# A change to a kernel

A Trainium2 kernel in raw Bass. Each change is traced through the code before it is run; then its result is given, and at the end why.

## The inputs

From the reference program:

~~~python
kernel_name = 'mk_decoder_preln_d2_seqx_r8_1dfb91'
~~~

The reference program's inputs, by name, type and shape:

~~~text
x: float32 [8, 128, 128]
ctx_1024: float32 [8, 128, 128]
mask_Bx1xSxS2_ik1: int32 [8, 1, 128, 128]
L0_attn_W_in: float32 [128, 128]
L0_attn_W_val: float32 [128, 128]
L0_attn_W_q: float32 [128, 128]
L0_attn_W_mix: float32 [4, 128]
L0_attn_W_rout: float32 [128, 128]
L0_attn_W_up: float32 [128, 128]
L0_attn_W_gate: float32 [128, 128]
L0_attn_W_down: float32 [128, 128]
L0_attn_logit_decay: float32 [4, 32]
L0_attn_initial_state: float32 [4, 32]
L0_xattn_Wq: float32 [128, 128]
L0_xattn_bq: float32 [128]
L0_xattn_Wk: float32 [128, 128]
L0_xattn_bk: float32 [128]
L0_xattn_Wv: float32 [128, 128]
L0_xattn_bv: float32 [128]
L0_xattn_Wo: float32 [128, 128]
L0_xattn_bo: float32 [128]
L0_ffn_router_w: float32 [16, 128]
L0_ffn_bias: float32 [16]
L0_ffn_gate_w: float32 [16, 128, 128]
L0_ffn_up_w: float32 [16, 128, 128]
L0_ffn_down_w: float32 [16, 128, 128]
L0_ffn_sh_gate_w: float32 [128, 256]
L0_ffn_sh_up_w: float32 [128, 256]
L0_ffn_sh_down_w: float32 [256, 128]
L1_attn_lt_w_in: float32 [384, 128]
L1_attn_lt_b_in: float32 [384]
L1_attn_lt_w_out: float32 [128, 128]
L1_attn_lt_b_out: float32 [128]
L1_attn_st_w_in: float32 [384, 128]
L1_attn_st_b_in: float32 [384]
L1_attn_st_w_out: float32 [128, 128]
L1_attn_st_b_out: float32 [128]
L1_attn_protos: float32 [8, 128]
L1_attn_fus_w: float32 [128, 256]
L1_attn_fus_b: float32 [128]
L1_ffn_centroids: float32 [8, 128]
L1_ffn_W1: float32 [8, 128, 512]
L1_ffn_b1: float32 [8, 512]
L1_ffn_W2: float32 [8, 512, 128]
L1_ffn_b2: float32 [8, 128]
~~~

## The kernel

This version passes the check below. Parts that the changes do not touch are left out, as marked.

~~~python
from contextlib import ExitStack
import concourse.bass as bass
from concourse import mybir
F32 = mybir.dt.float32
F16 = mybir.dt.float16
BF16 = mybir.dt.bfloat16
I32 = mybir.dt.int32
ALU = mybir.AluOpType
ACT = mybir.ActivationFunctionType
X = mybir.AxisListType.X
B, S, D = 8, 128, 128
H, HD = 16, 8
G, J = 4, 4
SLOT = 32
SPLIT_ROWS = 24
BITS = 6
# ... lines 17 to 21 left out
E0, E0ALL = 16, 18
E1, FC1 = 8, 4
HALF = 4
DEPTH = 3
# ... lines 26 to 33 left out
def program(nc, A, out):
    ctx = ExitStack()
    with ctx:
        def sb(name, shape, dt=F32):
            return ctx.enter_context(nc.sbuf_tensor(name, shape, dt))
        def pb(name, cols):
            return ctx.enter_context(nc.psum_tensor(name, [128, cols], F32))
        def sem(name):
            return ctx.enter_context(nc.semaphore(name))
        x_all = sb("x_all", [128, B, D])
# ... lines 44 to 51 left out
        ident = sb("ident", [128, 128])
# ... lines 53 to 68 left out
        b2_sb = sb("b2_sb", [E1, D])
# ... lines 70 to 91 left out
        probs = sb("probs", [128, 2, 2, 1024])
# ... lines 93 to 123 left out
        ranked = sb("ranked", [128, B, E0 + PAD])
        left = sb("left", [128, B, E0 + PAD])
        top8 = sb("top8", [128, B, 8])
        picked = sb("picked", [128, B, E0])
        wsum = sb("wsum", [128, B])
        comb = sb("comb", [128, E0ALL, B])
        ranked1 = sb("ranked1", [128, B, E1 + PAD])
# ... lines 131 to 137 stand in the diff
                            for name, dt in (("w0", F32), ("w0_hi", F16), ("w0_lo", F16)))
        silu_h = sb("silu_h", [128, DEPTH, 512])
        gated = sb("gated", [128, DEPTH, 512])
        gated_hi = sb("gated_hi", [128, DEPTH, 512], F16)
        gated_lo = sb("gated_lo", [128, DEPTH, 512], F16)
        w1, w1_hi, w1_lo = ([sb(f"{name}_{slot}", [128, width], dt) for slot in range(2)]
                            for name, width, dt in (("w1", 2 * 512 + FC1, F32), ("w1_hi", 2 * 512, F16),
                                                    ("w1_lo", 2 * 512, F16)))
        w1.append(wg[:, :])
# ... lines 147 to 152 stand in the diff
        PARTED = (bk7[:, 0:256], bk6[:, 256:512])
        TURNED = (bk5[:, 0:256], bk5[:, 256:512])
        bank_a, bank_b = sc[0][:, 0:512], sc[0][:, 512:1024]
        bank_c, bank_d = sc[1][:, 0:512], sc[1][:, 512:1024]
        GATE = (bank_a, bank_b, bk6[:, :])
        UP = (bank_c, bank_d, bk7[:, :])
        WEIGHTED = bk6[:, 0:256]
        own = lambda s, at: v_pad[:, s, :, :].rearrange("p g (i c) -> p (g i) c", c=48)[:, :, at:2 * HD:2]
        ld_wa, ld_wb, ld_const, ld_ident = (sem(n) for n in ("ld_wa", "ld_wb", "ld_const", "ld_ident"))
        ld_x = [sem("ld_x_a"), sem("ld_x_b")]
        ld_ctx_t, ld_ctx, ld_mask = ([sem(f"{n}_{k}") for k in "ab"] for n in ("ld_ctx_t", "ld_ctx", "ld_mask"))
        wait_held, wait_held_p = sem("wait_held"), sem("wait_held_p")
        ld_w0 = [sem("ld_w0a"), sem("ld_w0b"), sem("ld_w0c")]
        ld_w1 = [sem("ld_w1a"), sem("ld_w1b")]
        stored = sem("stored")
        ready, made = sem("ready"), sem("made")
        ln_stats, ln_step, xn_done, xnT_ps, xnT_sb, x_done, x_end = (
            sem(n) for n in ("ln_stats", "ln_step", "xn_done", "xnT_ps", "xnT_sb", "x_done", "x_end"))
        (a_mix_ps, a_mix, a_mixT, a_sub, a_exp, a_proj, a_sig, a_silu, a_upd, a_scan, a_upg, a_qs, a_rs, a_read,
         a_out) = (
            sem("a_" + n) for n in ("mix_ps", "mix", "mixT", "sub", "exp", "proj", "sig", "silu", "upd", "scan",
                                    "upg", "qs", "rs", "read", "out"))
        qk_ps, v_ps, rope_m, rope_rd, qkv_sb, v_sb = (
            sem(n) for n in ("qk_ps", "v_ps", "rope_m", "rope_rd", "qkv_sb", "v_sb"))
        u_hi, u_lo, u_stack_ps, u_qkT, u_s, u_max, u_mhi, u_m, u_qm_ps, u_qmT = (
            sem("u_" + n) for n in ("hi", "lo", "stack_ps", "qkT", "s", "max", "mhi", "m", "qm_ps", "qmT"))
        u_st, u_exp, u_vpad, u_av, u_avs, u_rsum, u_norm = (
            sem("u_" + n) for n in ("st", "exp", "vpad", "av", "avs", "rsum", "norm"))
        u_moved = [sem("u_moved_a"), sem("u_moved_b")]
        u_parted, u_turned = sem("u_parted"), sem("u_turned")
        o_ps = sem("o_ps")
        (d_seg_ps, d_onehot, d_bits_m, d_bits, d_cnt_ps, d_long, d_short_ps, d_lx, d_short, d_shT_ps,
         d_shT, e_mask, e_q, e_any) = (
            sem(n) for n in ("d_seg_ps", "d_onehot", "d_bits_m", "d_bits", "d_cnt_ps", "d_long",
                             "d_short_ps", "d_lx", "d_short", "d_shT_ps", "d_shT", "e_mask", "e_q", "e_any"))
        r_ps, r_low, r_exp, r_gates, gT_ps, gT_sb, b2_ps, chained = (
            sem(n) for n in ("r_ps", "r_low", "r_exp", "r_gates", "gT_ps", "gT_sb", "b2_ps", "chained"))
# ... lines 190 to 195 stand in the diff
        XT_B, XT_C, XT_D, XT_F = 2, 6, 8, 12
        LN_B, LN_C, LN_D, LN_F = 2, 6, 8, 16
        X_HI = {LN_C: 0, LN_F: 2}
        XN_OF = {LN_C: XN_C, LN_F: XN_F}
        XT_OF = {LN_C: XT_C, LN_F: XT_F}
        ROUTED = {LN_C: 0, LN_F: 2}
        UNITS_D = 8
# ... lines 203 to 207 left out
        def long(j):
            return Pair("long", j, UNITS_D + 4 * j, j)
        def segment(j):
            return Pair("segment", j, UNITS_D + 2 + 4 * j, None)
        def given(j):
            return Pair("given", j, UNITS_D + 2 * B + 2 * j, B // 2 + j)
        def slot_of(p):
            return 2 if p.kind == "given" and p.i % 2 == 0 else 0
        def place(n):
# ... lines 217 to 222 stand in the diff
            return (n % 2, n // 2) if n < 4 else (n // 2, n % 2)
        def slot_c(e):
            return e % DEPTH if e else DEPTH
        def slot_f(e):
            return e % 2 if e else 2
        def rows_of(p):
            return bk6[:, 256:512] if p.kind == "long" and p.i == 0 else bk5[:, 0:256]
# ... lines 230 to 250 left out
        def attention_de(stage):
            n = B // 2
            order = [pair(j) for j in range(n) for pair in (long, segment)] + [given(j) for j in range(n)]
            count = len(order)
# ... lines 255 to 267 left out
        def _(sp):
            for h in range(2):
                half = slice(HALF * h, HALF * (h + 1))
                sp.dma_start(x_all[:, half, :], A["x"][half].rearrange("b s d -> s b d")).then_inc(ld_x[h], 16)
            sp.dma_start(wa[:, :], A["wa"]).then_inc(ld_wa, 16)
            sp.dma_start(decay_in[:, :], A["decay"]).then_inc(ld_wa, 16)
            sp.dma_start(bias_in[:, :], A["bias"].partition_broadcast(2)).then_inc(ld_const, 16)
            sp.dma_start(small[:, :], A["small"]).then_inc(ld_const, 16)
            sp.dma_start(wb[:, :], A["wb"]).then_inc(ld_wb, 16)
            sp.dma_start(rope[:, :], A["rope"]).then_inc(ld_wb, 16)
            sp.dma_start(wd[:, :], A["wd"]).then_inc(ld_wb, 16)
            sp.dma_start(lt_bo[:, :], A["lt_bo"]).then_inc(ld_wb, 16)
            sp.dma_start(r_w[:, :], A["r_w"]).then_inc(ld_wb, 16)
            sp.dma_start(r_bias[:, :], A["r_bias"].partition_broadcast(128)).then_inc(ld_wb, 16)
            sp.dma_start(b2_sb[:, :], A["b2"]).then_inc(ld_wb, 16)
            for e in range(DEPTH):
                sp.dma_start(w0[slot_c(e)][:, :], A["w0"][e]).then_inc(ld_w0[e], 16)
            for i in range(B // 2):
                if i >= 2:
                    sp.wait_ge(v_ps, 2 * i - 2)
                sp.dma_start(ctxT[:, i % 2, :, :], A["ctx_t"][i]).then_inc(ld_ctx_t[i % 2], 16)
            def move_weighted(n):
                s = n % 2
                sp.wait_ge(u_avs, n + 1)
                if n >= 2:
                    sp.wait_ge(u_norm, n - 1)
                for half in range(2):
                    sp.dma_start(num_sum[64 * half:64 * half + 64, s, :, :], weighted_sb[:, s, half, :])\
# ... lines 296 to 307 stand in the diff
            load_pair(0)
            load_pair(1)
            for e in range(2):
                sp.dma_start(w1[slot_f(e)][:, :], A["w1"][e]).then_inc(ld_w1[e], 16)
            for n in range(UNITS_D, given(0).n):
                move_weighted(n)
            for i in range(2, B // 2):
                sp.wait_ge(u_vpad, given(i - 2).n + 2)
                sp.wait_ge(e_any, 3 * (i - 2) + 1)
                load_pair(i)
            sp.wait_ge(f_wlo, 1)
            sp.dma_start(w1[0][:, :], A["w1"][2]).then_inc(ld_w1[0], 16)
            def load_w1(e, slot):
                sp.wait_ge(f_wlo, e - 1)
                sp.wait_ge(f_gelu, 8 * e - 8)
# ... lines 323 to 327 left out
            sp.wait_ge(f_wlo, E1 - 2)
            sp.wait_ge(f_gelu, 8 * E1 - 16)
            sp.dma_start(w1[1][:, :], A["w1"][E1 - 1]).then_inc(ld_w1[1], 16)
            sp.wait_ge(f_acc, 2 * E1)
            sp.dma_start(out.rearrange("b s d -> s b d"), x_all[:, :, :]).then_inc(stored, 16)
            sp.wait_ge(stored, 16)
        @block.gpsimd
        def _(pool):
            def rsqrt(group, count, at=0):
# ... lines 337 to 339 left out
                pool.tensor_scalar(var, mv[:, at:at + count, 1], EPS, None, ALU.add).then_inc(ln_step, 1)
                pool.wait_ge(ln_step, LN_STEPS * group + 1)
                pool.tensor_tensor(rstd[:, at:at + count], var, minus_half[:, 0:count], ALU.pow).then_inc(ln_step, 1)
# ... lines 343 to 366 left out
            def weights_low(e, slot):
                pool.wait_ge(c_whi, e + 1)
                pool.tensor_tensor(w0_lo[slot][:, :], w0[slot][:, :], w0_hi[slot][:, :], ALU.subtract)\
                    .then_inc(c_wlo, 1)
# ... lines 371 to 377 left out
            def copy_values(p, s):
# ... lines 379 to 384 left out
                else:
                    pool.wait_ge(qkv_sb, n + 1 - UNITS_D)
# ... lines 387 to 390 left out
            def split_high(p, s):
# ... lines 392 to 402 left out
                else:
                    pool.wait_ge(qkv_sb, n + 1 - UNITS_D)
# ... lines 405 to 454 left out
            def gated_low(n, k):
                pool.wait_ge(c_ghi, n + 1)
                pool.tensor_tensor(gated_lo[:, k % DEPTH, :], gated[:, k % DEPTH, :], gated_hi[:, k % DEPTH, :],
                                   ALU.subtract).then_inc(c_glo, 1)
# ... lines 459 to 483 left out
        def _(act):
            def evac_xT(dst, src, count):
                act.wait_ge(xnT_ps, count)
                act.activation(dst, src, ACT.Copy).then_inc(xnT_sb, 1)
            def evac_parts(ffn, h):
                t, bank = slice(h * 512, (h + 1) * 512), (bk6 if ffn == LN_F and h else bk5)[:, :]
                evac_xT(xnT_all[:, t], bank, XT_OF[ffn] + h + 1)
                act.activation(xT_hi[:, t], bank, ACT.Copy).then_inc(x_hi, 1)
            act.dma_start(ident[:, :], A["ident"]).then_inc(ld_ident, 16)
# ... lines 493 to 498 left out
            for h in range(2):
                act.wait_ge(a_proj, h + 1)
                act.activation(wg[:, h * 512:(h + 1) * 512], (bank_a, bank_b)[h], ACT.Sigmoid).then_inc(a_sig, 1)
# ... lines 502 to 509 left out
            def weights_high(e, count, slot):
                act.wait_ge(ld_w0[slot % DEPTH], 16 * count)
                if not (isinstance(e, int) and e <= DEPTH):
                    act.wait_ge(c_y, 2 * e - 4 if not isinstance(e, int) else
                                1 + max(n for n in range(2 * E0ALL) if place(n)[0] == e - DEPTH))
                act.activation(w0_hi[slot][:, :], w0[slot][:, :], ACT.Copy).then_inc(c_whi, 1)
            def weights1_high(e, count, slot):
                act.wait_ge(ld_w1[slot % 2], 16 * count)
                if not (isinstance(e, int) and e <= 2):
                    act.wait_ge(f_y, 2 * e - 2)
                act.activation(w1_hi[slot][:, :], w1[slot][:, 0:1024], ACT.Copy).then_inc(f_whi, 1)
            def exp(n, half):
                act.wait_ge(u_st, 2 * n + 2 - half)
                act.activation(probs[:, n % 2, half, :], sc[half][:, :], ACT.Exp, scale=HD ** -0.5).then_inc(u_exp, 1)
            def values_in(r, s):
# ... lines 525 to 527 left out
                act.activation(qkv[:, s, 2 * D:], bk6[:, 384:512], ACT.Copy).then_inc(v_sb, 1)
            def inputs(r, s):
                act.wait_ge(u_vpad, r.n - 1 + s)
                act.wait_ge(qk_ps, r.n + s + 1)
                act.activation(qkv[:, s, :], bk5[:, 0:384], ACT.Copy).then_inc(qkv_sb, 1)
            def stacks(n, s):
                act.wait_ge(u_stack_ps, n + 1)
                act.activation(qkT[:, n % 3, :, :].rearrange("p a b -> p (a b)"), bk7h, ACT.Copy).then_inc(u_qkT, 1)
# ... lines 536 to 605 left out
            def silu(n, k):
                act.wait_ge(c_gu, n + 1)
                act.activation(silu_h[:, k % DEPTH, :], GATE[k % DEPTH], ACT.Silu).then_inc(c_silu, 1)
            def gated_high(n, k):
                act.wait_ge(c_act, n + 1)
                act.activation(gated_hi[:, k % DEPTH, :], gated[:, k % DEPTH, :], ACT.Copy).then_inc(c_ghi, 1)
            silu(0, 0)
            silu(1, 1)
            gated_high(0, 0)
            silu(2, 2)
            gated_high(1, 1)
            evac_parts(LN_C, 1)
            gated_high(2, 2)
            silu(3, 3)
# ... lines 620 to 629 stand in the diff
                        weights_high(DEPTH * p + k // 2 + 1, p + 1 + (k // 2 + 1) // DEPTH, (k // 2 + 1) % DEPTH)
                    gated_high(2 * DEPTH * p + k, k)
            for k in range(2 * DEPTH):
                silu(2 * E0ALL - 2 * DEPTH + k, k)
# ... lines 634 to 639 stand in the diff
                for fc in range(FC1):
                    act.wait_ge(f_h, 4 * n + fc + 1)
                    act.activation(hid[:, k % 2, fc, :], (bank_a, bank_b, bank_c, bank_d)[fc], ACT.Gelu,
                                   bias=w1[slot][:, 1024 + fc:1025 + fc]).then_inc(f_gelu, 1)
            def hidden_high(n, k):
                for fc in range(2, FC1):
                    act.wait_ge(f_gelu, 4 * n + fc + 1)
                    act.activation(hid_hi[:, k % 2, fc, :], hid[:, k % 2, fc, :], ACT.Copy).then_inc(f_hi_a, 1)
# ... lines 648 to 651 left out
            hidden_high(1, 1)
            weights1_high(2, 2, 0)
            router_exp(LN_F, 1)
            for k in range(2, 4):
                gelu(k, k)
                hidden_high(k, k)
            for h in range(2):
                act.wait_ge(gT_ps, h + 1)
                act.activation(gatesT[:, h * 512:(h + 1) * 512], (bk6, bk7)[h][0:E1, :], ACT.Copy).then_inc(gT_sb, 1)
            with act.Fori(1, E1 // 2 - 1) as p:
                for k in range(4):
                    if k % 2 == 1:
                        weights1_high(2 * p + k // 2 + 1, p + 1 + k // 2, (k // 2 + 1) % 2)
                    gelu(4 * p + k, k)
                    hidden_high(4 * p + k, k)
            for k in range(4):
                if k == 1:
                    weights1_high(E1 - 1, E1 // 2, 1)
                gelu(2 * E1 - 4 + k, k)
                hidden_high(2 * E1 - 4 + k, k)
        @block.tensor
        def _(pe):
            def transposes(dst, first, count, at=0):
                for k in range(count):
                    pe.wait_ge(xn_done, first + k + 1)
# ... lines 677 to 735 left out
            def heads(p, s, half, rows, stationary, moving, swap):
# ... lines 737 to 740 left out
                for g in range(G):
                    for jj in range(2):
                        r = slice(32 * (2 * half + jj), 32 * (2 * half + jj) + rows)
                        mm = pe.matmul(sc[half][:, jj * 512 + g * 128:jj * 512 + (g + 1) * 128],
                                       stationary(r, g), moving(r, g), start=not mask, stop=True,
                                       skip_group_check=mask)
                return mm
            def scores(p, s, half):
                n = p.n + s
                rows = SPLIT_ROWS + BITS if p.kind == "segment" else SPLIT_ROWS
# ... lines 751 to 756 stand in the diff
                    pe.wait_ge(u_exp, 2 * n - 2)
                if half == 1 and n >= 1:
                    pe.wait_ge(u_exp, 2 * n - 1)
                heads(p, s, half, rows, lambda r, g: qkT[r, n % 3, g, :], lambda r, g: qkT[r, n % 3, 4 + g, :],
                      False).then_inc(u_s, 1)
            def scores_T(q, s, half, more):
                n = q.n + s
                pe.wait_ge(u_qmT, n + 1)
                if half == 0 and more:
# ... lines 766 to 780 left out
            def weigh(n, s, half, r):
# ... lines 782 to 787 left out
                pe.wait_ge(u_exp, 2 * n + 2 - half)
# ... lines 789 to 836 left out
            def inputs(r, s, q):
                if r.kind == "cross":
# ... lines 839 to 854 left out
                    add_bias(bk6[:, 384:512], B_V, 128)
                    pe.matmul(bk6[:, 384:512], context, wb[:, 4 * D:5 * D], start=False, stop=True,
                              skip_group_check=True).then_inc(v_ps, 1)
                elif r.kind in ("long", "segment"):
                    at, bias = (0, B_LT) if r.kind == "long" else (3, B_ST)
# ... lines 860 to 867 stand in the diff
                    if s == (1 if r.i else 0) and r.kind == "long":
                        if r.i >= 1:
                            pe.wait_ge(d_lx, 9 * r.i - 3)
                        if r.i >= 2:
                            pe.wait_ge(d_short, r.i - 1)
                            pe.wait_ge(d_shT, r.i - 1)
                        for k in range(2):
                            mm = pe.matmul(bk4[:, 384 + 8 * k:392 + 8 * k], xnT[:, k * S:(k + 1) * S], wd[:, 10 * D:],
# ... lines 876 to 913 left out
            def late_fusion(late, r):
# ... lines 915 to 917 left out
                for s in range(2):
                    dst = bk4[:, 256 + 128 * s:384 + 128 * s]
                    add_bias(dst, B_FUS, 128)
                    pe.matmul(dst, longT[:, s, :], wd[:, 8 * D:9 * D], start=False, stop=False,
                              skip_group_check=True)
                    mm = pe.matmul(dst, shortT[:, s, :], wd[:, 9 * D:10 * D], start=False, stop=True,
                                   skip_group_check=True)
                mm.then_inc(o_ps, 1)
            def logits(ffn, h):
                bank, weights, width = (bk4, bk5 if ffn == LN_C else bk7)[h], *{LN_C: (r_w[:, 0:E0], E0), LN_F: (r_w[:, E0:], E1)}[ffn]
# ... lines 928 to 940 left out
            def gate_up(e, n, k):
                slot, h = k // 2 % DEPTH, k % 2
                if isinstance(n, int):
                    e, h = place(n)
                    slot = slot_c(e)
                if h == 0:
                    pe.wait_ge(c_wlo, e + 1)
                t = slice(h * 512, (h + 1) * 512)
                for bank, c in ((GATE[k % DEPTH], slice(0, 128)), (UP[k % DEPTH], slice(128, 256))):
                    pe.matmul(bank, w0_hi[slot][:, c], xT_hi[:, t], start=True, stop=False)
                    pe.matmul(bank, w0_lo[slot][:, c], xT_hi[:, t], start=False, stop=False)
                    mm = pe.matmul(bank, w0_hi[slot][:, c], xT_lo[:, t], start=False, stop=True)
                mm.then_inc(c_gu, 1)
            def hidden(e, n, k, chunks=range(FC1)):
# ... lines 955 to 961 left out
                for fc in chunks:
                    if not (isinstance(n, int) and n == 0):
                        pe.wait_ge(f_gelu, 4 * n - 3 + fc)
                    bank, c = (bank_a, bank_b, bank_c, bank_d)[fc], slice(fc * 128, (fc + 1) * 128)
                    pe.matmul(bank, w1_hi[slot][:, c], xT_hi[:, t], start=True, stop=False)
                    pe.matmul(bank, w1_lo[slot][:, c], xT_hi[:, t], start=False, stop=False)
                    pe.matmul(bank, w1_hi[slot][:, c], xT_lo[:, t], start=False, stop=True).then_inc(f_h, 1)
            def stage(r, p, q, nxt=None, late=None, ahead=None, last=None):
# ... lines 970 to 1031 left out
                if last:
                    pe.wait_ge(x_lo, X_HI[last] + 1)
# ... lines 1034 to 1061 left out
            def down(n, k):
                slot = slot_c(place(n)[0]) if isinstance(n, int) else k // 2 % DEPTH
                pe.wait_ge(c_ghi, n + 1)
                pe.wait_ge(c_glo, n + 1)
                early = isinstance(n, int) and n < 2 * DEPTH
                shared = early and place(n)[0] < 2
                bank = (bk4, bk5)[n // DEPTH if early else k % 2]
                if early and n == 0:
                    pe.wait_ge(x_done, 2 + B // 2)
                if early and n == DEPTH:
                    pe.wait_ge(r_low, ROUTED[LN_C] + 2)
                if not shared:
                    pe.wait_ge(c_acc, n if early else n - 1)
                for b in range(HALF):
                    t = slice(b * 128, (b + 1) * 128)
                    first = n % DEPTH == 0 and b == 0 if shared else True
                    dst, g_hi, g_lo = bank[:, t], gated_hi[:, k % DEPTH, t], gated_lo[:, k % DEPTH, t]
                    pe.matmul(dst, g_hi, w0_hi[slot][:, 256:384], start=first, stop=False, skip_group_check=shared)
# ... lines 1080 to 1085 stand in the diff
            transposes(bk5[:, :], XN_C + 4, 4)
            down(1, 1)
# ... lines 1088 to 1105 stand in the diff
                if isinstance(n, int) and n < 4:
                    slot = slot_f(place1(n)[0])
                pe.wait_ge(f_hi_d, 2 * n + 2)
                pe.wait_ge(f_hi_a, 2 * n + 2)
                if not first:
                    pe.wait_ge(f_acc, n - 1)
                for b in range(HALF):
                    t = slice(b * 128, (b + 1) * 128)
                    dst = (bk4, bk5)[h][:, t]
                    for fc in range(FC1):
                        c = slice(512 + fc * 128, 512 + (fc + 1) * 128)
                        pe.matmul(dst, hid_hi[:, h, fc, t], w1_hi[slot][:, c], start=b == 0 and fc == 0, stop=False,
                                  skip_group_check=True)
                        pe.matmul(dst, hid_hi[:, h, fc, t], w1_lo[slot][:, c], start=False, stop=False,
                                  skip_group_check=True)
# ... lines 1121 to 1143 left out
            for b in range(B):
                mm = pe.transpose((bk6, bk7)[b // HALF][0:E1, b % HALF * 128:b % HALF * 128 + 128],
                                  gates1[:, b, :], ident[:, :])
                if b % HALF == HALF - 1:
                    mm.then_inc(gT_ps, 1)
            for h in range(2):
                pe.wait_ge(gT_sb, h + 1)
                for b in range(HALF):
                    t = h * 512 + b * 128
                    mm = pe.matmul((bk6, bk7)[h][:, b * 128:(b + 1) * 128], gatesT[:, t:t + 128], b2_sb[:, :],
                                   start=True, stop=True)
                mm.then_inc(b2_ps, 1)
            with pe.Fori(1, E1 // 2 - 1) as p:
                for k in range(4):
                    hidden(2 * p + (k + 1) // 2, 4 * p + k + 1, (k + 1) % 4)
                    mixed(4 * p + k, k, False)
            last = 2 * E1 - 4
            for k in range(4):
                if k < 3:
                    hidden(E1 - 2 + (k + 1) // 2, last + k + 1, k + 1)
                mixed(last + k, k, False)
        @block.vector
        def _(dve):
            def norm_stats(first, count, group, at=0, early=0):
                dve.sem_inc(wait_held, 1)
                for k in range(early, count):
                    op = dve.bn_stats(stats[:, at + k, :], seq(first + k))
                op.then_inc(ln_stats, 1)
                dve.wait_ge(ln_stats, 2 * group + 1)
                dve.sem_inc(wait_held, 1)
                for k in range(count):
                    op = dve.bn_aggr(mv[:, at + k, :], stats[:, at + k, :])
                op.then_inc(ln_stats, 1)
# ... lines 1177 to 1180 left out
            def norm_apply(first, count, group, at=0, scale=rstd):
                dve.wait_ge(ln_step, LN_STEPS * group + LN_STEPS)
                for k in range(count):
                    dve.tensor_scalar(xn[:, at + k, :], seq(first + k), mv[:, at + k, 0:1],
                                      scale[:, at + k:at + k + 1], ALU.subtract, ALU.mult).then_inc(xn_done, 1)
# ... lines 1186 to 1217 left out
            def update(h):
                t = slice(h * 512, (h + 1) * 512)
                dve.wait_ge(a_silu, h + 1)
                dve.tensor_tensor(cand[:, t], cand[:, t], wg[:, t], ALU.mult).then_inc(a_upd, 1)
# ... lines 1222 to 1228 left out
            def read(h):
                t = slice(h * 512, (h + 1) * 512)
                dve.wait_ge(a_proj, 7 + 2 * h)
                dve.tensor_tensor(wg[:, t], (bank_a, bank_b)[h], states[:, t], ALU.mult).then_inc(a_qs, 1)
                dve.wait_ge(a_proj, 8 + 2 * h)
                dve.wait_ge(a_silu, 3 + h)
                dve.tensor_tensor(local_gate[:, t], (bank_c, bank_d)[h], local_gate[:, t], ALU.mult).then_inc(a_upg, 1)
# ... lines 1236 to 1239 left out
                dve.tensor_tensor(states[:, t], (bk6, bk7)[h][:, :], wg[:, t], ALU.mult).then_inc(a_read, 1)
            def add_read(h):
                xs = x_all[:, HALF * h:HALF * (h + 1), :].rearrange("p b d -> p (b d)")
                dve.wait_ge(a_out, h + 1)
                dve.tensor_tensor(xs, (bk4, sc[0])[h][:, 0:512], xs, ALU.add).then_inc(x_done, 1)
# ... lines 1245 to 1253 left out
            def maxima(p, s, half):
                n, (q_all, _, top) = p.n + s, stacks_of(p)
                dve.wait_ge(u_s, 2 * n + half + 1)
                dve.tensor_reduce(smax[:, s, 8 * half:8 * half + 8],
                                  sc[half][:, :].rearrange("p (h k) -> p h k", k=S), X, ALU.max).then_inc(u_max, 1)
# ... lines 1259 to 1263 left out
                dve.tensor_scalar(slots[:, :, :, top], m, -1.0 / MAX_SCALE, None, ALU.mult).then_inc(u_mhi, 1)
                dve.wait_ge(u_mhi, n + 1)
                dve.scalar_tensor_tensor(slots[:, :, :, top + 1], m, -1.0 / MAX_SCALE, slots[:, :, :, top],
                                         ALU.mult, ALU.subtract).then_inc(u_m, 1)
# ... lines 1268 to 1293 left out
            def rotate(p, s):
# ... lines 1295 to 1299 left out
                dve.tensor_tensor(rope_s[:, s, :], bk5[:, 256:512], rope[:, 256:512], ALU.mult).then_inc(rope_rd, 1)
                dve.wait_ge(rope_rd, n + 1)
                dve.tensor_tensor(qkv[:, s, 0:2 * D], rope_c[:, s, :], rope_s[:, s, :], ALU.add).then_inc(rope_m, 1)
            def inputs_segment(p):
# ... lines 1304 to 1312 left out
                dve.tensor_tensor(seg_c[:, :, :], seg_c[:, :, :], falling, ALU.mult).then_inc(d_lx, 1)
# ... lines 1314 to 1321 left out
                dve.tensor_tensor(seg_code[:, :, :, :], code.unsqueeze(1).to_broadcast(wide),
                                  onehot[:, :, :].unsqueeze(2).to_broadcast(wide), ALU.mult).then_inc(d_lx, 1)
                dve.wait_ge(d_lx, 9 * i + 5)
                dve.tensor_reduce(seg_bits[:, :, :].rearrange("p s c -> p (s c)"),
                                  seg_code[:, :, :, :].rearrange("p s c e -> p (s c) e"), X, ALU.add).then_inc(d_bits_m, 1)
            def counts(p):
# ... lines 1328 to 1330 left out
                dve.tensor_tensor(seg_cnt[:, :, :], in_each, onehot[:, :, :], ALU.mult).then_inc(d_lx, 1)
                dve.wait_ge(d_lx, 9 * i + 6)
                dve.tensor_reduce(seg_m[:, :, 2], seg_cnt[:, :, :], X, ALU.add).then_inc(d_lx, 1)
# ... lines 1334 to 1360 left out
            def outputs(q):
                at = bk4[:, 256:512].rearrange("p (s d) -> p s d", s=2)
                if q.kind == "cross":
                    dve.wait_ge(o_ps, q.i + 1)
                    dve.tensor_tensor(both(q.i), at, both(q.i), ALU.add).then_inc(x_done, 1)
                elif q.kind == "given":
                    dve.wait_ge(x_done, OUT_D + q.i + 1)
                    dve.wait_ge(u_norm, q.n + 2)
                    for s in range(2):
                        xs = x_all[:, 2 * q.i + s, :].rearrange("p (g h c) -> p h g c", g=G, h=2)
# ... lines 1371 to 1373 left out
                elif q.kind == "segment":
                    dve.wait_ge(o_ps, OUT_B + q.i + 1)
                    dve.tensor_tensor(both(q.i), at, both(q.i), ALU.add).then_inc(x_done, 1)
            def short_rows(q):
                dve.wait_ge(d_long, q.i + 1)
                for s in range(2):
                    op = dve.scalar_tensor_tensor(short[:, s, :], bk4[:, 256 + 128 * s:384 + 128 * s],
                                                  lone[:, q.i % 2, s, 1:2], lone_x[:, q.i % 2, s, :], ALU.mult,
                                                  ALU.add)
                op.then_inc(d_short, 1)
            def gate(n, k):
# ... lines 1385 to 1390 stand in the diff
                dve.tensor_tensor(xT_lo[:, t], xnT_all[:, t], xT_hi[:, t], ALU.subtract).then_inc(x_lo, 1)
            def both(i):
                return x_all[:, 2 * i:2 * i + 2, :]
            chain = [0]
            def link(op):
                chain[0] += 1
                op.then_inc(chained, 1)
                dve.wait_ge(chained, chain[0])
            def of_half(h):
                return slice(HALF * h, HALF * (h + 1))
            def top(k, values, rest, width, h):
                half = range(HALF * h, HALF * (h + 1))
# ... lines 1403 to 1441 left out
            def route_select(h):
# ... lines 1443 to 1446 left out
                wide = lambda a: a.unsqueeze(3).to_broadcast([128, HALF, 4, 4])
                scores = sg_b[:, of_half(h), :].rearrange("p b (g c) -> p b g c", c=4)
                r4 = ranked[:, of_half(h), 0:E0].rearrange("p b (g c) -> p b g c", c=4)
                link(dve.tensor_tensor(r4, scores, wide(sel), ALU.mult))
                link(dve.tensor_tensor(r4, r4, wide(out_of), ALU.add))
            def route_top(h):
                top(4, ranked, left, E0, h)
            def route_weights(h):
                s, total = sg[:, of_half(h), :], wsum[:, of_half(h)]
                link(dve.tensor_tensor(s, s, picked[:, of_half(h), :], ALU.mult))
# ... lines 1457 to 1464 stand in the diff
                link(dve.tensor_scalar(s, s, 1.0, None, ALU.add))
                link(dve.reciprocal(r, s))
                top(2, ranked1, left1, E1, h)
            def route1_weights(h):
                s, r, total = sg[:, of_half(h), 0:E1], ranked1[:, of_half(h), 0:E1], wsum[:, of_half(h)]
                link(dve.tensor_tensor(s, r, picked[:, of_half(h), 0:E1], ALU.mult))
                link(dve.tensor_reduce(total, s, X, ALU.add))
                link(dve.reciprocal(total, total))
                wide = total.unsqueeze(2).to_broadcast([128, HALF, E1])
                dve.tensor_tensor(gates1[:, of_half(h), :], s, wide, ALU.mult).then_inc(r_gates, 1)
# ... lines 1475 to 1551 left out
            def add_experts(y, done, weights, e, n, k, h, before):
                dve.wait_ge(y, n + 1)
                if before is not None:
                    dve.wait_ge(done, before + 1)
                for b in range(HALF):
                    bb = HALF * h + b
                    w = weights[:, e, bb:bb + 1] if isinstance(e, int) else one(weights[:, bass.ds(e, 1), bb:bb + 1])
                    op = dve.scalar_tensor_tensor(x_all[:, bb, :], (bk4, bk5)[k % 2][:, b * 128:(b + 1) * 128], w,
                                                  x_all[:, bb, :], ALU.mult, ALU.add)
                op.then_inc(done, 1)
            def add_shared(h):
                xs = x_all[:, of_half(h), :].rearrange("p b d -> p (b d)")
                dve.wait_ge(c_y, DEPTH * h + 2)
                dve.tensor_tensor(xs, (bk4, bk5)[h][:, :], xs, ALU.add).then_inc(c_acc, 2)
            def of_step(n):
                return place(n)[0], n, n, place(n)[1], last_of_half(n)
# ... lines 1568 to 1582 left out
            gate(4, 4)
            route_compare(1)
            add_shared(1)
            gate(5, 5)
            route_select(1)
            gate(6, 6)
            route_top(1)
            route_weights(1)
# ... lines 1591 to 1612 stand in the diff
                for fc in range(2):
                    dve.wait_ge(f_gelu, 4 * n + fc + 1)
                    dve.tensor_copy(hid_hi[:, k % 2, fc, :], hid[:, k % 2, fc, :]).then_inc(f_hi_d, 1)
            def hidden_low(n, k, fp):
                fc = slice(2 * fp, 2 * fp + 2)
# ... lines 1618 to 1643 left out
            for h in range(2):
                xs = x_all[:, of_half(h), :].rearrange("p b d -> p (b d)")
# ... lines 1646 to 1654 left out
            last = 2 * E1 - 4
# ... lines 1656 to 1659 left out
def kernel(**inputs):
# ... lines 1661 to 1675 left out
    rows = lambda w: w.reshape(G, 2, 2 * HD, D).transpose(1, 0, 2, 3).reshape(D, D)
    pairs = lambda t: np.ascontiguousarray(t.reshape(B // 2, 2, 128, 128).transpose(0, 2, 1, 3))
    gate = np.concatenate([a[R0 + "sh_gate_w"].reshape(D, 2, 128).transpose(1, 0, 2), a[R0 + "gate_w"]])
    up = np.concatenate([a[R0 + "sh_up_w"].reshape(D, 2, 128).transpose(1, 0, 2), a[R0 + "up_w"]])
    down = np.concatenate([a[R0 + "sh_down_w"].reshape(2, 128, D), a[R0 + "down_w"]])
# ... lines 1681 to 1717 left out
~~~

## The check

Each version is built for the chip and then run in the instruction-level simulator with its race detector on. The run must end, and the outputs must be finite and agree with the reference within bounds. A version can fail by a data race, a semaphore race, a deadlock, NaN or inf, wrong values, a read of memory that it has not written, or a refusal by the build. The simulator fills memory that was never written with NaN and refuses most reads of bytes that still belong to an earlier tile.

## Change 1, to the kernel above

~~~diff
--- before.py
+++ after.py
@@ -131,7 +131,7 @@
         left1 = sb("left1", [128, B, E1 + PAD])
         comb1 = sb("comb1", [128, E1, B])
         gates1 = sb("gates1", [128, B, E1])
-        gatesT = sb("gatesT", [E1, B * S])
+        gatesT = sb("gatesT", [E0, B * S])
         xT_hi = sb("xT_hi", [128, B * S], F16)
         xT_lo = sb("xT_lo", [128, B * S], F16)
         w0, w0_hi, w0_lo = ([sb(f"{name}_{slot}", [128, 3 * 128], dt) for slot in range(DEPTH + 1)]
@@ -147,6 +147,7 @@
         w1_hi.append(cand[:, 0:512].bitcast(F16))
         w1_lo.append(cand[:, 512:1024].bitcast(F16))
         hid, hid_hi, hid_lo = (a[:, :, :, :].rearrange("p s h (c t) -> p s (h c) t", c=2) for a in (probs, p_hi, p_lo))
+        gate_rows = probs[:, :, :, :].rearrange("p s h (a t) -> p (s h a) t", a=2)
         sc = [pb("sc0", 1024), pb("sc1", 1024)]
         bk4, bk5, bk6, bk7 = (pb(f"bk{n}", 512) for n in (4, 5, 6, 7))
         bk7h = bk7[:, :].bitcast(F16)
@@ -190,6 +191,9 @@
         x_hi, x_lo = sem("x_hi"), sem("x_lo")
         c_whi, c_wlo, c_gu, c_silu, c_act, c_ghi, c_glo, c_y, c_acc = (
             sem("c_" + n) for n in ("whi", "wlo", "gu", "silu", "act", "ghi", "glo", "y", "acc"))
+        c_gates, c_gT_ps, c_gT, c_folded, c_yT, c_rows = (
+            sem("c_" + n) for n in ("gates", "gT_ps", "gT", "folded", "yT", "rows"))
+        ld_gates = [sem(f"ld_gates_{k}") for k in range(2 * DEPTH)]
         f_whi, f_wlo, f_h, f_gelu, f_hi_d, f_hi_a, f_lo, f_y, f_acc = (
             sem("f_" + n) for n in ("whi", "wlo", "h", "gelu", "hi_d", "hi_a", "lo", "y", "acc"))
         XN_B, XN_C, XN_D, XN_F = 8, 16, 24, 40
@@ -217,6 +221,7 @@
             if n < 2 * DEPTH:
                 return (0, 1, 2, 1, 0, 2)[n], n // DEPTH
             return {33: (17, 0), 34: (16, 1)}.get(n, (n // 2, n % 2))
+        FOLDED = 10
         def last_of_half(n):
             return max((m for m in range(n) if place(m)[1] == place(n)[1]), default=None)
         def place1(n):
@@ -296,12 +301,20 @@
                       .then_inc(u_moved[s], 16)
             for n in range(LAST_B):
                 move_weighted(n)
-            with sp.Fori(1, E0ALL // DEPTH) as p:
-                for slot in range(DEPTH):
-                    sp.wait_ge(c_whi, DEPTH * (p - 1) + slot + 1)
-                    sp.wait_ge(c_wlo, DEPTH * (p - 1) + slot + 1)
-                    sp.dma_start(w0[slot][:, :], A["w0"][bass.ds(DEPTH * p + slot, 1)].rearrange("a d n -> (a d) n"))\
-                      .then_inc(ld_w0[slot], 16)
+            def spread_gates(n):
+                e, h = place(n)
+                sp.wait_ge(c_gT, h + 1)
+                if n >= FOLDED + 2 * DEPTH:
+                    sp.wait_ge(c_folded, n - 2 * DEPTH - FOLDED + 1)
+                sp.dma_start(gate_rows[:, n % (2 * DEPTH), :], gatesT[e - 2:e - 1, 512 * h:512 * h + 512]
+                             .to_broadcast([128, 512])).then_inc(ld_gates[n % (2 * DEPTH)], 16)
+            for e in range(DEPTH, E0ALL):
+                sp.wait_ge(c_whi, e - DEPTH + 1)
+                sp.wait_ge(c_wlo, e - DEPTH + 1)
+                sp.dma_start(w0[e % DEPTH][:, :], A["w0"][e]).then_inc(ld_w0[e % DEPTH], 16)
+                if 2 * e >= FOLDED:
+                    spread_gates(2 * e)
+                    spread_gates(2 * e + 1)
             def load_pair(i):
                 sp.dma_start(ctx_tok[:, i % 2, :, :], A["ctx"][i]).then_inc(ld_ctx[i % 2], 16)
                 sp.dma_start(mask_in[:, i % 2, :, :], A["mask"][i]).then_inc(ld_mask[i % 2], 16)
@@ -620,10 +633,22 @@
             router_exp(LN_C, 1)
             gated_high(3, 3)
             weights_high(DEPTH, 2, 0)
-            for k in range(4, 2 * DEPTH):
-                silu(k, k)
-                gated_high(k, k)
-            with act.Fori(1, E0ALL // DEPTH - 1) as p:
+            def gates_T(h):
+                act.wait_ge(c_gT_ps, h + 1)
+                act.activation(gatesT[:, h * 512:(h + 1) * 512], (bk4, bk5)[h][0:E0, :], ACT.Copy).then_inc(c_gT, 1)
+            silu(4, 4)
+            gated_high(4, 4)
+            silu(5, 5)
+            gates_T(0)
+            gated_high(5, 5)
+            for k in range(2 * DEPTH):
+                silu(2 * DEPTH + k, k)
+                if k % 2 == 0:
+                    weights_high(DEPTH + k // 2 + 1, 2 + (k // 2 + 1) // DEPTH, (k // 2 + 1) % DEPTH)
+                gated_high(2 * DEPTH + k, k)
+                if k == 2:
+                    gates_T(1)
+            with act.Fori(2, E0ALL // DEPTH - 1) as p:
                 for k in range(2 * DEPTH):
                     silu(2 * DEPTH * p + k, k)
                     if k % 2 == 0:
@@ -634,6 +659,9 @@
                 if k < 2:
                     weights_high(E0ALL - 2 + k, E0ALL // DEPTH, k + 1)
                 gated_high(2 * E0ALL - 2 * DEPTH + k, k)
+            for h in range(2):
+                act.wait_ge(c_y, 2 * E0ALL - 2 + h + (h == 1))
+                act.activation(gate_rows[:, 2 * DEPTH + h, :], (bk4, bk5)[h][:, :], ACT.Copy).then_inc(c_yT, 1)
             attention_de(stage)
             def gelu(n, k):
                 slot = slot_f(place1(n)[0]) if isinstance(n, int) else k // 2
@@ -751,6 +779,8 @@
                 pe.wait_ge(u_qkT, n + 1)
                 if n == 0 and half == 0:
                     pe.wait_ge(x_done, 2)
+                if n == UNITS_D and half == 0:
+                    pe.wait_ge(c_acc, FOLDED + 2)
                 if p.kind == "given":
                     pe.wait_ge(e_mask, p.i + 1)
                 if half == 0 and n >= 2:
@@ -860,8 +890,6 @@
                     pe.wait_ge(xnT_sb, XT_D + r.i + 1)
                     if s == 1 or r.kind == "segment":
                         pe.wait_ge(qkv_sb, r.n + s - UNITS_D)
-                    elif r.i == 0:
-                        pe.wait_ge(c_acc, 2 * E0ALL)
                     add_bias(bk5[:, 0:384], bias, 384)
                     pe.matmul(bk5[:, 0:384], xnT[:, s * S:(s + 1) * S], wd[:, at * D:(at + 3) * D],
                               start=False, stop=True, skip_group_check=True).then_inc(qk_ps, 1)
@@ -1080,6 +1108,32 @@
                     pe.matmul(dst, g_hi, w0_lo[slot][:, 256:384], start=False, stop=False, skip_group_check=shared)
                     mm = pe.matmul(dst, g_lo, w0_hi[slot][:, 256:384], start=False, stop=True, skip_group_check=shared)
                 mm.then_inc(c_y, 1)
+            def down_folded(n, k):
+                slot = slot_c(place(n)[0]) if isinstance(n, int) else k // 2 % DEPTH
+                bank = (bk4, bk5)[place(n)[1] if isinstance(n, int) else k % 2]
+                first = isinstance(n, int) and n < FOLDED + 2
+                pe.wait_ge(c_ghi, n + 1)
+                pe.wait_ge(c_glo, n + 1)
+                if first:
+                    pe.wait_ge(c_acc, n - 1)
+                g_hi, g_lo = gated_hi[:, k % DEPTH, :], gated_lo[:, k % DEPTH, :]
+                pe.matmul(bank[:, :], w0_hi[slot][:, 256:384], g_hi, start=first, stop=False, skip_group_check=True)
+                pe.matmul(bank[:, :], w0_lo[slot][:, 256:384], g_hi, start=False, stop=False, skip_group_check=True)
+                pe.matmul(bank[:, :], w0_hi[slot][:, 256:384], g_lo, start=False, stop=True, skip_group_check=True)\
+                  .then_inc(c_y, 1)
+            def turn_gates(h):
+                pe.wait_ge(c_gates, h + 1)
+                pe.wait_ge(c_acc, 3 * h + 3)
+                for b in range(HALF):
+                    mm = pe.transpose((bk4, bk5)[h][0:E0, 128 * b:128 * b + 128], comb[:, E0ALL - E0:, HALF * h + b],
+                                      ident[:, :])
+                mm.then_inc(c_gT_ps, 1)
+            def turn_rows(h):
+                pe.wait_ge(c_yT, h + 1)
+                for b in range(HALF):
+                    mm = pe.transpose((bank_a, bank_b)[h][:, 128 * b:128 * b + 128],
+                                      gate_rows[:, 2 * DEPTH + h, 128 * b:128 * b + 128], ident[:, :])
+                mm.then_inc(c_rows, 1)
             gate_up(1, 1, 1)
             gate_up(2, 2, 2)
             down(0, 0)
@@ -1088,18 +1142,34 @@
             logits(LN_C, 1)
             pe.wait_ge(x_lo, 2)
             for k in range(2 * DEPTH):
+                if k == 4:
+                    turn_gates(0)
                 if k >= 2:
                     down(k, k)
                 gate_up((k + 3) // 2, k + 3, (k + 3) % (2 * DEPTH))
-            with pe.Fori(1, E0ALL // DEPTH - 1) as p:
+            for k in range(2 * DEPTH):
+                n = 2 * DEPTH + k
+                if k == 1:
+                    turn_gates(1)
+                if k < 2:
+                    pe.wait_ge(c_gT, k + 1)
+                if n < FOLDED:
+                    down(n, k)
+                else:
+                    down_folded(n, k)
+                gate_up((n + 3) // 2, n + 3, (k + 3) % (2 * DEPTH))
+            with pe.Fori(2, E0ALL // DEPTH - 1) as p:
                 for k in range(2 * DEPTH):
-                    down(2 * DEPTH * p + k, k)
+                    down_folded(2 * DEPTH * p + k, k)
                     gate_up(DEPTH * p + (k + 3) // 2, 2 * DEPTH * p + k + 3, (k + 3) % (2 * DEPTH))
             last = 2 * E0ALL - 2 * DEPTH
             for k in range(2 * DEPTH):
-                down(last + k, k)
+                down_folded(last + k, k)
                 if k < DEPTH:
                     gate_up((last + k + 3) // 2, last + k + 3, k + 3)
+                if k == 2 * DEPTH - 2:
+                    turn_rows(0)
+            turn_rows(1)
             attention_de(stage)
             def mixed(n, k, first):
                 slot, h = k // 2, k % 2
@@ -1385,6 +1455,15 @@
                 dve.wait_ge(c_silu, n + 1)
                 dve.tensor_tensor(gated[:, k % DEPTH, :], UP[k % DEPTH], silu_h[:, k % DEPTH, :], ALU.mult)\
                    .then_inc(c_act, 1)
+            def loads(n):
+                return (n - FOLDED) // (2 * DEPTH) + 1
+            def gate_folded(n, k, count):
+                silu = silu_h[:, k % DEPTH, :]
+                dve.wait_ge(c_silu, n + 1)
+                dve.wait_ge(ld_gates[k % (2 * DEPTH)], 16 * count)
+                dve.tensor_tensor(silu, silu, gate_rows[:, k % (2 * DEPTH), :], ALU.mult).then_inc(c_folded, 1)
+                dve.wait_ge(c_folded, n - FOLDED + 1)
+                dve.tensor_tensor(gated[:, k % DEPTH, :], UP[k % DEPTH], silu, ALU.mult).then_inc(c_act, 1)
             def low_part(ffn, h):
                 t = slice(h * 512, (h + 1) * 512)
                 dve.wait_ge(x_hi, X_HI[ffn] + h + 1)
@@ -1457,8 +1536,10 @@
                 link(dve.tensor_reduce(total, s, X, ALU.add))
                 link(dve.tensor_scalar(total, total, 1e-20, None, ALU.add))
                 link(dve.reciprocal(total, total))
-                link(dve.scalar_tensor_tensor(comb[:, E0ALL - E0:, of_half(h)].rearrange("p e b -> p b e"), s, 2.5,
-                                              total.unsqueeze(2).to_broadcast([128, HALF, E0]), ALU.mult, ALU.mult))
+                dve.scalar_tensor_tensor(comb[:, E0ALL - E0:, of_half(h)].rearrange("p e b -> p b e"), s, 2.5,
+                                         total.unsqueeze(2).to_broadcast([128, HALF, E0]), ALU.mult, ALU.mult)\
+                   .then_inc(c_gates, 1)
+                dve.wait_ge(c_gates, h + 1)
             def route1_scores(h):
                 s, r = sg[:, of_half(h), 0:E1], ranked1[:, of_half(h), 0:E1]
                 dve.wait_ge(r_exp, ROUTED[LN_F] + h + 1)
@@ -1591,22 +1672,31 @@
             gate(7, 7)
             add_experts(c_y, c_acc, comb, *of_step(5))
             gate(8, 8)
-            with dve.Fori(1, E0ALL // DEPTH - 1) as p:
+            for k in range(2 * DEPTH):
+                n = 2 * DEPTH + k
+                if n < FOLDED:
+                    add_experts(c_y, c_acc, comb, n // 2, n, k, k % 2, n - 2)
+                if n + 3 < FOLDED:
+                    gate(n + 3, k + 3)
+                else:
+                    gate_folded(n + 3, k + 3, loads(n + 3))
+            with dve.Fori(2, E0ALL // DEPTH - 1) as p:
                 for k in range(2 * DEPTH):
-                    n = 2 * DEPTH * p + k
-                    add_experts(c_y, c_acc, comb, DEPTH * p + k // 2, n, k, k % 2, n - 2)
-                    gate(2 * DEPTH * p + k + 3, k + 3)
+                    gate_folded(2 * DEPTH * p + k + 3, k + 3, p + (k + 3) // (2 * DEPTH) - ((k + 3) % (2 * DEPTH) < FOLDED % (2 * DEPTH)))
             last = 2 * E0ALL - 2 * DEPTH
-            for k in range(2 * DEPTH):
-                if k == 2 * DEPTH - 1:
-                    norm_apply(0, 2, LN_D)
-                add_experts(c_y, c_acc, comb, *of_step(last + k))
-                if k < DEPTH:
-                    gate(last + k + 3, k + 3)
-                if k == DEPTH:
-                    dve.wait_ge(c_acc, last + k + 1)
-                    norm_stats(0, 2, LN_D)
-            dve.wait_ge(c_acc, 2 * E0ALL)
+            for k in range(DEPTH, 2 * DEPTH):
+                gate_folded(last + k, k, loads(last + k))
+            def add_rows(h):
+                xs = x_all[:, of_half(h), :].rearrange("p b d -> p (b d)")
+                dve.wait_ge(c_rows, h + 1)
+                dve.wait_ge(c_acc, FOLDED + h)
+                dve.tensor_tensor(xs, (bank_a, bank_b)[h], xs, ALU.add).then_inc(c_acc, 1)
+            add_rows(0)
+            dve.wait_ge(c_acc, FOLDED + 1)
+            norm_stats(0, 2, LN_D)
+            norm_apply(0, 2, LN_D)
+            add_rows(1)
+            dve.wait_ge(c_acc, FOLDED + 2)
             attention_de(stage)
             dve.wait_ge(x_end, B // 2)
             def hidden_high(n, k):
~~~

### Trace

1. The hunks, in order.
- `gatesT` grows from E1=8 to E0=16 partitions, with the same bytes per partition.
- `gate_rows` is a view of `probs`: 8 rows of 512 fp32.
- There are 12 new semaphores: `c_gates, c_gT_ps, c_gT, c_folded, c_yT, c_rows` and six `ld_gates`. `FOLDED = 10` is new.
- SP unrolls the w0 loads and adds `spread_gates`.
- ACT adds `gates_T`, peels six steps, and copies bk4/bk5 into rows 6 and 7.
- PE moves a wait on `c_acc` from `inputs` to `scores`. It adds `down_folded`, `turn_gates` and `turn_rows`.
- DVE adds `gate_folded` and `add_rows`. `route_weights` now signals `c_gates`, and `add_experts` stops after n=9.

2. Space and semaphores. Fewer than 130 semaphores are visible in all, against the 256 on the core, of which some are reserved. `gatesT` costs 4 KiB per partition as before, and `gate_rows` costs nothing.

3. Does `c_acc` still carry the right numbers? `place` gives (0,0),(1,0),(2,0),(1,1),(0,1),(2,1) for n=0..5. `add_shared(0)` brings it to 2, step 2 to 3, `add_shared(1)` to 5, step 5 to 6, and steps 6 to 9 to 10. `add_rows` brings it to 11 and then 12. The waits `FOLDED + h` (10, 11) and `FOLDED + 2` (12) match these totals.

4. `turn_gates(0)` runs at k=4, before `down(4)`. It waits `c_gates` 1 and `c_acc` 3, so step 2 has read bk4. `down(3..5)` use bk5. The next bk4 write is `down(6,0)`, which first waits `c_gT` 1, and ACT's copy raises that. `turn_gates(1)` waits `c_acc` 6, so step 5 has read bk5, and `down(7)` waits `c_gT` 2. The input `comb[:, 2:, b]` is [128,16] and the output is [16,128] fp32, which fits `(bk4, bk5)[h][0:E0, ...]`.

5. Can `route_weights(1)` write `comb` while PE reads it for half 0? DVE runs `add_shared(1)` before `route_weights(1)`, and that waits `c_y` 5. This is `down(4)`, which PE issues after `turn_gates(0)`, and matmuls complete in order. The two are ordered.

6. Is there a cycle around `gates_T`?
- h=0: ACT waits after `silu(5)`. PE reaches the transpose after `down(3)` and `gate_up(6)`, and the latter needs weights 3, converted before `silu(4)`. The hidden DVE lines must hold `route_weights(0)` before step 2, which uses `comb`, and both stand before `gate(4)`.
- h=1: ACT waits after `gated_high(8)`. That needs `gate(8)`, which needs `gate_up(8)` (issued in the first PE loop) and step 5 (`c_y` 6). `weights_high(5)` needs `c_y` 6 and load 5, and load 5 stands before `spread_gates(10)`. PE is held before `down(7)`, and nothing up to `gated_high(8)` needs `down(7)`. There is no cycle.

7. SP. Load e waits `c_whi` and `c_wlo` at e-2, the same values as the old loop. At e=5 it spreads 10 and 11, waiting `c_gT` 1 and 2. Load 6 is behind that, and ACT wants it only at n=10, after `gates_T(1)`. At e=8, n=16 waits `c_folded` 1 (n=10's read of row 4) and n=17 waits 2. Load 9 is wanted at ACT step 16, while `gate_folded(11)` is far earlier. At e=17, n=34 and 35 wait 19 and 20, the reads of 28 and 29.

8. Which row and half? n=10 gives place (5,0), so gatesT row 3, and `comb` offset 2+3=5. n=33 gives (17,0), row 15 and first half, into `gate_rows` row 3. n=34 gives (16,1). These agree with `slot_c(place(n)[0])` and the bank choice in `down_folded`. The source is one partition repeated 128 times with a contiguous last dimension. The Trainium skill's DMA page lets a DMA source repeat. Whether the builder takes `to_broadcast` on an SBUF partition dimension is not printed.

9. Load counts for DVE. Peeled: n=10..14 gives `loads` 1. Fori p=2: k=0 is n=15, 2+0-1=1; k=1 is n=16, 2; k=3 is n=18, 2+1-1=2; k=5 is n=20, 2. The last trip p=4, k=5 is n=32, 4+1-1=4, and (32-10)//6+1=4. The tail is 33..35: n=33 gives 4 (loads 15, 21, 27, 33) and n=34 gives 5 (10, 16, 22, 28, 34). Each `ld_gates` semaphore has one DMA in flight, since the reload waits on `c_folded`.

10. `gate_folded` overwrites `silu_h` in place and waits `c_folded` n-9 before reading it, so the same-engine read is guarded. The reuse of `silu_h`, `gated` and the UP bank goes through `c_gu`. `gate_up(n)` follows `down(n-3)` or `down_folded(n-3)`, which waited `c_ghi` and `c_glo`.

11. PSUM accumulation. For n=10 and 11, `start=True` falls only on the first matmul, over all 512 columns of bk4 and bk5. The `c_acc` waits 9 and 10 show that steps 8 and 9 have been read. All later ones have start False, with k%2 parity in the Fori. The stationary [f,d] and moving [f,512 tokens] give [d,token], the transposed result. One fp32 bank holds 512 columns. Nothing else printed writes bk4 or bk5 in this span.

12. Tail. ACT waits `c_y` 34: downs 0..33 are complete, and 32 and 33 are the last for half 0. For h=1 it waits 36. `turn_rows(0)` comes after `down_folded(34)` and waits `c_yT` 1. ACT has then finished every silu, so bank_a and bank_b are free. ACT's path to that copy needs `gate_up(35)`, issued at k=2, and never `down(35)`. Transposing rows 6 and 7 gives [token,d], matching `xs` "p (b d)".

13. The removed PE wait guarded bk5 against the old `add_experts`. Now bk5's last reader is ACT's copy, and PE waited `c_yT` 2 in `turn_rows(1)`. Banks a and b are read by `add_rows`, and the first `scores` half 0 at n=8 waits `c_acc` 12. `exp(8)` overwrites `probs` only after PE's `scores_T`, behind `turn_rows`. Earlier readers of `probs` are PE's weigh matmuls, before `turn_gates`.

14. `norm_stats(0,2,LN_D)` now depends on `down_folded(34)` through `c_rows`. If Pool's `rsqrt(LN_D)` stood before `gated_low(34)`, this would be a cycle. The Pool lines are left out and cannot be settled here. Any hidden wait on `c_acc` above 12 would hang too, but no printed one exists. `norm_apply` writes before `add_rows(1)` and touches only sequences 0 and 1, whose sum `c_acc` 11 covers.

15. Arithmetic. The routing weight multiplies silu before the hi/lo split, and the down projection is linear, so the sum over experts is unchanged. Experts 3 and 4 (n=6..9) still go through `add_experts`, and shared experts 0 and 1 and expert 2 are untouched.

16. Weighing. No printed line yields a certain fault. The riskiest new access is the row-broadcast DMA into `gate_rows` over rows still in use. It is closed by `sp.wait_ge(c_folded, n - 2 * DEPTH - FOLDED + 1)`. What remains open is Pool's unseen order and the builder's view of the broadcast. The forecast is that the version should pass.

Verdict before the run: it passes the check (chance of passing: 82 in 100).

### Result

The version was refused by the build.

~~~text
ValueError: Cannot broadcast partition dimension for SBTensorHandle or PSumTensorHandle
  line 1806, in kernel: program(nc, args, out)
  line 272, in program: @block.sync
  line 316, in _: spread_gates(2 * e)
  line 310, in spread_gates: .to_broadcast([128, 512])).then_inc(ld_gates[n % (2 * DEPTH)], 16)
~~~

## Trying a fix

The message says that `to_broadcast` may not widen the partition dimension of an on-chip tensor. Lines 316 and 310 are the first `spread_gates(2 * e)` (e=5) and its source, one partition of `gatesT` widened from [1, 512] to [128, 512]. Step 8 had left this open. The repair supplies a DRAM source: each half of `gatesT` is stored once into part of `out`, which the last store overwrites whole, SP waits for completion, and rows are broadcast from there. No other memory is needed. The growth of `gatesT` to E0=16 partitions also breaks two later lines: ACT copies `[0:E1, :]`, 8 partitions, into all 16, and PE multiplies 16 partitions by `b2_sb` with 8. Both need `gatesT[0:E1, ...]`.

~~~diff
--- before.py
+++ after.py
@@ -192,6 +192,6 @@
         c_whi, c_wlo, c_gu, c_silu, c_act, c_ghi, c_glo, c_y, c_acc = (
             sem("c_" + n) for n in ("whi", "wlo", "gu", "silu", "act", "ghi", "glo", "y", "acc"))
-        c_gates, c_gT_ps, c_gT, c_folded, c_yT, c_rows = (
-            sem("c_" + n) for n in ("gates", "gT_ps", "gT", "folded", "yT", "rows"))
+        c_gates, c_gT_ps, c_gT, c_kept, c_folded, c_yT, c_rows = (
+            sem("c_" + n) for n in ("gates", "gT_ps", "gT", "kept", "folded", "yT", "rows"))
         ld_gates = [sem(f"ld_gates_{k}") for k in range(2 * DEPTH)]
         f_whi, f_wlo, f_h, f_gelu, f_hi_d, f_hi_a, f_lo, f_y, f_acc = (
@@ -304,8 +304,12 @@
             def spread_gates(n):
                 e, h = place(n)
-                sp.wait_ge(c_gT, h + 1)
+                kept = out[h, 0:4 * E0, :].rearrange("(e a) d -> e (a d)", a=4)
+                if n < FOLDED + 2:
+                    sp.wait_ge(c_gT, h + 1)
+                    sp.dma_start(kept, gatesT[:, 512 * h:512 * h + 512]).then_inc(c_kept, 16)
+                    sp.wait_ge(c_kept, 16 * (h + 1))
                 if n >= FOLDED + 2 * DEPTH:
                     sp.wait_ge(c_folded, n - 2 * DEPTH - FOLDED + 1)
-                sp.dma_start(gate_rows[:, n % (2 * DEPTH), :], gatesT[e - 2:e - 1, 512 * h:512 * h + 512]
+                sp.dma_start(gate_rows[:, n % (2 * DEPTH), :], kept[e - 2:e - 1, :]
                              .to_broadcast([128, 512])).then_inc(ld_gates[n % (2 * DEPTH)], 16)
             for e in range(DEPTH, E0ALL):
@@ -686,5 +690,5 @@
             for h in range(2):
                 act.wait_ge(gT_ps, h + 1)
-                act.activation(gatesT[:, h * 512:(h + 1) * 512], (bk6, bk7)[h][0:E1, :], ACT.Copy).then_inc(gT_sb, 1)
+                act.activation(gatesT[0:E1, h * 512:(h + 1) * 512], (bk6, bk7)[h][0:E1, :], ACT.Copy).then_inc(gT_sb, 1)
             with act.Fori(1, E1 // 2 - 1) as p:
                 for k in range(4):
@@ -1221,5 +1225,5 @@
                 for b in range(HALF):
                     t = h * 512 + b * 128
-                    mm = pe.matmul((bk6, bk7)[h][:, b * 128:(b + 1) * 128], gatesT[:, t:t + 128], b2_sb[:, :],
+                    mm = pe.matmul((bk6, bk7)[h][:, b * 128:(b + 1) * 128], gatesT[0:E1, t:t + 128], b2_sb[:, :],
                                    start=True, stop=True)
                 mm.then_inc(b2_ps, 1)
~~~

The source is now DRAM, where widening a size-1 dimension should be accepted. `kept` is [16, 512] per half, and the two stores are serialised by waits for 16 and 32 on `c_kept`. The waits add no cycle, since SP already waited for both halves at e=5. The final store comes after every row was used. Risks are reading `out` in the kernel and Pool's unseen order around `norm_stats`, as step 14 warned. Chance of passing: 66 in 100.

The patched version passed the check.

The run confirms that the widened DRAM source is accepted and that all orders and values hold in the simulator; the patched version was not run on a chip. The patch cures the fault and keeps the folding. It gives up the direct copy from `gatesT`: SP now stands still until each half's store has landed. A DRAM source is one repair, not the only one that the message allows: DMAs whose source is not widened could copy the row to one partition after another. The two `gatesT[0:E1, ...]` hunks were not tested alone.

## Why change 1 failed

The builder does not widen dimension 0 of an SBUF or PSUM tensor, because that dimension is the partition dimension. The rule comes from the message. It fits the Trainium skill's SBUF page, where a compute operand's dimension 0 must step exactly one row, and its DMA page, where the partitions of an SBUF side come from dimension 0 only. No instruction order or semaphore value plays a part. Before the change, the printed broadcast loads all read DRAM inputs from `A`, and `gatesT` with E1 partitions agreed with both of its partner operands.

On a chip. The build refuses this version, so no program exists and nothing reaches a chip.

The trace in hindsight. Step 8 reached the faulty call and noted that "Whether the builder takes `to_broadcast` on an SBUF partition dimension is not printed". Just before that it leaned on the sentence that a DMA source may repeat, which does not say that the repeat may stand in the partition dimension. The `partition_broadcast` loads of the passing kernel gave no precedent for an SBUF source.

Step 2 weighed the new `gatesT` shape only in bytes, and no step visited its old users, the `activation` after `gT_ps` and the matmul with `b2_sb`. The first build stopped before it reached either, and no run shows how their mismatch would have been reported.

Step 16's "No printed line yields a certain fault" is therefore false. The recounted semaphore values in steps 3, 7 and 9 hold. Pool's order, which step 14 left open, makes no deadlock in the patched version.

To carry over. When a change widens an SBUF or PSUM operand with `to_broadcast`, as a DMA source or elsewhere, check that the widened dimension is a free one and not dimension 0. When a change alters a tensor's partition count, check every unchanged `[:, ...]` use against its partner operand's partitions.
